# A change to a kernel

A Trainium2 kernel in raw Bass for eight cores. Each change is traced through the code before it is run; then its result is given, and at the end why.

## The inputs

From the reference program:

~~~python
kernel_name = 'mk_dlrm_tower_d1_rec_r8_1a91f6'
~~~

The reference program's inputs, by name, type and shape, before any split over the cores:

~~~text
dense_ctx: float32 [2048, 16]
ids: int32 [2048, 32]
tbl_0: float32 [1000, 256]
tbl_1: float32 [12500, 256]
tbl_2: float32 [1250, 256]
tbl_3: float32 [12500, 256]
tbl_4: float32 [1000, 256]
tbl_5: float32 [1000, 256]
tbl_6: float32 [1000, 256]
tbl_7: float32 [1000, 256]
tbl_8: float32 [12500, 256]
tbl_9: float32 [1250, 256]
tbl_10: float32 [1000, 256]
tbl_11: float32 [1250, 256]
tbl_12: float32 [1000, 256]
tbl_13: float32 [1250, 256]
tbl_14: float32 [1250, 256]
tbl_15: float32 [12500, 256]
tbl_16: float32 [1250, 256]
tbl_17: float32 [12500, 256]
tbl_18: float32 [1250, 256]
tbl_19: float32 [1250, 256]
tbl_20: float32 [12500, 256]
tbl_21: float32 [1000, 256]
tbl_22: float32 [12500, 256]
tbl_23: float32 [12500, 256]
tbl_24: float32 [1250, 256]
tbl_25: float32 [1000, 256]
tbl_26: float32 [1250, 256]
tbl_27: float32 [1250, 256]
tbl_28: float32 [1250, 256]
tbl_29: float32 [1000, 256]
tbl_30: float32 [1000, 256]
tbl_31: float32 [1000, 256]
W_top1: float32 [512, 512]
b_top1: float32 [512]
W_top2: float32 [512, 256]
b_top2: float32 [256]
W_top3: float32 [256, 1]
~~~

## The kernel

This version passes the check below.

~~~python
from contextlib import ExitStack
import concourse.bass as bass
from concourse import mybir
from concourse.alu_op_type import AluOpType as ALU
NCORES = 8
P = 128
NFIELD = 32
NDIM = 256
NCHUNK = NDIM // P
NDENSE = 16
NSLOT = P // NFIELD
NPAIR = NFIELD * (NFIELD - 1) // 2
NCLASS = 2
NROW = NFIELD // NCLASS
SKEW = NFIELD + NCLASS
RUN = SKEW // 2
NPICK = P
SIZES = (16, 16, 16, 8, 8)
PARTS = ((0, 1), (2,), (3,), (4,))
PAIR = 2 * NFIELD
UNIT = 2
SINGLES = 2
ROUND = 4
RING = 16
AHEAD = 4
LOAD_BEHIND = (1, 4)
NHID = (4, 512, 256)
BATCH_BEFORE_DOTS = {"pick": 2}
BATCH_AFTER_DOTS = {"turn": 0, "features": 4}
LATE_BATCH_BEFORE_DOTS = {"pick": 2, "features": 7}
LATE_BATCH_AFTER_DOTS = {"turn": 0}
PART_BEFORE_DOTS = {"score": 12}
PART_AFTER_DOTS = {"layer1a": 4, "layer1b": 6, "flip": 8, "layer2": 10, "layer3": 14}
TILED_BEFORE_DOTS = {"score": 10}
TILED_AFTER_DOTS = {"layer1a": 4, "layer1b": 4, "flip": 6, "layer2": 8, "layer3": 12}
def pair_rows():
    rows = []
    for start in range(0, (NPAIR + NDENSE) // NCLASS, NPICK):
        for a in range(NCLASS):
            for feature in range(start, start + NPICK):
                n, k = divmod(feature, RUN)
                row, field = divmod(SKEW * n + k + 1, NFIELD)
                i, j = sorted((NCLASS * row + a, field))
                rows.append(NPAIR + n if i == j else i * (NFIELD - 1) - i * (i - 1) // 2 + j - i - 1)
    return rows
def batches():
    return [(sum(SIZES[:b]), n) for b, n in enumerate(SIZES)]
def part_ranges():
    starts = [first for first, n in batches()]
    return [(starts[p[0]], sum(SIZES[b] for b in p)) for p in PARTS]
def plan(ngroup):
    sizes = [UNIT] * ((ngroup - SINGLES) // UNIT) + [1] * SINGLES
    units = [(sum(sizes[:u]), n) for u, n in enumerate(sizes)]
    rounds = [(first, ROUND) for first in range(0, ngroup - ROUND, ROUND)] + [(ngroup - ROUND, ROUND - 1), (ngroup - 1, 1)]
    ends = [first + n for first, n in batches()]
    part_ends = [first + n for first, n in part_ranges()]
    last, last_part = len(ends) - 1, len(part_ends) - 1
    def stages_at(unit, of_batch, of_late_batch, of_part, of_tiled_part):
        first, n = unit
        at = [(stage, b) for b in range(last)
              for stage, after in (of_batch if b < last - 1 else of_late_batch).items()
              if first < ends[b] + after <= first + n]
        at += [(stage, p) for p in range(last_part - 1)
               for stage, after in (of_part if len(PARTS[p]) > 1 else of_tiled_part).items()
               if first < part_ends[p] + after <= first + n]
        return at
    stages = []
    for u, unit in enumerate(units):
        stages.append(("rows", u))
        stages += stages_at(unit, BATCH_BEFORE_DOTS, LATE_BATCH_BEFORE_DOTS, PART_BEFORE_DOTS,
                            TILED_BEFORE_DOTS)
        stages += [("dots", w) for w in (u - 1, u) if w >= 0 and (sum(units[w]) in ends) == (w == u)]
        stages += stages_at(unit, BATCH_AFTER_DOTS, LATE_BATCH_AFTER_DOTS, PART_AFTER_DOTS,
                            TILED_AFTER_DOTS)
    stages.append(("finish", last_part))
    return units, rounds, stages
def dlrm_tower(nc, early, table, consts, out):
    fp32 = mybir.dt.float32
    int32 = mybir.dt.int32
    uint32 = mybir.dt.uint32
    ACT = mybir.ActivationFunctionType
    ngroup = early.shape[1] - P - 1
    units, rounds, stages = plan(ngroup)
    batch = batches()
    nbatch, nunit = len(batch), len(units)
    last = nbatch - 1
    K1, nhid1, nhid2 = NHID
    M1 = nhid1 // P
    NHALF = K1 // NCLASS
    assert NHALF == 2 and NROW == NDENSE
    part = part_ranges()
    npart = len(part)
    last_part = npart - 1
    part_of = {b: p for p, of in enumerate(PARTS) for b in of}
    samples = [n * NSLOT for first, n in part]
    tiles = [P // n for n in samples]
    outs1 = [nhid1 // t for t in tiles]
    outs2 = [nhid2 // t for t in tiles]
    assert all(n * t == P for n, t in zip(samples, tiles))
    NXP = 2
    HALF_ROWS = NROW // NHALF
    unit_of_end = {first + n: u for u, (first, n) in enumerate(units)}
    round_ending = {unit_of_end[first + n]: r for r, (first, n) in enumerate(rounds)}
    round_of = {g: r for r, (first, n) in enumerate(rounds) for g in range(first, first + n)}
    batch_of = {g: b for b, (first, n) in enumerate(batch) for g in range(first, first + n)}
    ctx = ExitStack()
    with ctx:
        def sb(name, shape, dt=fp32):
            return ctx.enter_context(nc.sbuf_tensor(name, shape, dt))
        def pb(name, shape):
            return ctx.enter_context(nc.psum_tensor(name, shape, fp32))
        def sem(name):
            return ctx.enter_context(nc.semaphore(name))
        early_sb = sb("early_sb", [P, ngroup + 1 + P], int32)
        places_sb = early_sb[:, 0:ngroup + 1]
        ident = early_sb[:, ngroup + 1:].bitcast(fp32)
        row_of = sb("row_of", [P, ngroup], int32)
        rows = sb("rows", [P, ngroup, NDIM])
        rows_t = sb("rows_t", [P, RING, NCHUNK, P])
        dots = [sb(f"dots{b}", [P, NROW, NFIELD]) for b in range(nbatch)]
        square = [sb(f"square{b}", [P, 1 + NROW * SKEW]) for b in range(nbatch)]
        feat = sb("feat", [P, nbatch, NROW * RUN])
        consts_sb = sb("consts_sb", list(consts.shape))
        ncap = 1 + nbatch * NROW
        small_sizes = sorted({n for n in samples if n < P})
        widths = [ncap, M1, nhid2, nhid2, K1 * nhid1, M1 * nhid2]
        for n in small_sizes:
            widths += [nhid1 * n // P, nhid2 * n // P, nhid2 * n // P, n]
        starts = [sum(widths[:i]) for i in range(len(widths) + 1)]
        fields = [consts_sb[:, left:right] for left, right in zip(starts, starts[1:])]
        cap_dense, bias1_t, bias2, weight3, w1_flat, w2_flat = fields[0:6]
        small_parts = {n: fields[6 + 4 * i:10 + 4 * i] for i, n in enumerate(small_sizes)}
        w1_sb = w1_flat.rearrange("p (k n) -> p k n", n=nhid1)
        w2_sb = w2_flat.rearrange("p (k n) -> p k n", n=nhid2)
        feat_t = sb("feat_t", [P, K1, ngroup * NSLOT])
        sum1 = [sb(f"sum1_{p}", [P, outs1[p]]) for p in range(npart)]
        hid1 = [sb(f"hid1_{p}", [P, outs1[p]]) for p in range(npart)]
        weighed = [sb(f"weighed{p}", [P, outs2[p]]) for p in range(npart)]
        part_score = sb("part_score", [P, npart])
        y_row = sb("y_row", [1, ngroup * NSLOT])
        xp = [pb(f"xp{i}", [P, UNIT, NCHUNK, P]) for i in range(NXP)]
        gp = [pb(f"gp{i}", [P, ROUND * P]) for i in range(2)]
        mlp = [pb(f"mlp{i}", [P, nhid1]) for i in range(4)]
        early_loaded = sem("early_loaded")
        consts_loaded = sem("consts_loaded")
        row_of_ready = sem("row_of_ready")
        gathered = [sem(f"gathered{u}") for u in range(nunit)]
        transposed = sem("transposed")
        rows_t_act = sem("rows_t_act")
        rows_t_dve = sem("rows_t_dve")
        multiplied = sem("multiplied")
        dots_act = sem("dots_act")
        dots_dve = sem("dots_dve")
        turned = sem("turned")
        feat_ready = sem("feat_ready")
        first_ready = sem("first_ready")
        feat_transposed = sem("feat_transposed")
        feat_t_ready = sem("feat_t_ready")
        layer1_done = sem("layer1_done")
        sum1_ready = sem("sum1_ready")
        flipped = sem("flipped")
        hid1_ready = sem("hid1_ready")
        layer2_done = sem("layer2_done")
        part_score_ready = sem("part_score_ready")
        layer3_done = sem("layer3_done")
        y_ready = sem("y_ready")
        y_stored = sem("y_stored")
        def features_psum(b, h):
            return (xp[0][:, 0, 0, :], mlp[3][:, 0:P])[h] if b == last else mlp[1 + 2 * h][:, 0:P]
        def layer1_psum(p):
            return gp[0][:, 0:outs1[p]] if p == last_part else mlp[0][:, 0:outs1[p]]
        def flip_psum(p):
            return xp[0][:, 0, 0, 0:outs1[p]] if p == last_part else mlp[1][:, 0:outs1[p]]
        def layer2_psum(p):
            return xp[1][:, 0, 0, 0:outs2[p]] if p == last_part else mlp[2][:, 0:outs2[p]]
        def layer3_psum(p):
            return gp[1][0:1, 0:samples[p]] if p == last_part else mlp[3][0:1, 0:samples[p]]
        def sample_range(first, n):
            return slice(first * NSLOT, (first + n) * NSLOT)
        def rows_t_taken(engine, u):
            if u % 2 == 0:
                engine.wait_ge(rows_t_act, u // 2 + 1)
            else:
                engine.wait_ge(rows_t_dve, u // 2 + 1)
        def rows_t_at(u):
            first, n = units[u]
            return rows_t[:, first % RING:first % RING + n, :, :]
        def round_dots(r, slot):
            q = slice(NFIELD * slot, NFIELD * (slot + 1))
            first, n = rounds[r]
            b = batch_of[first]
            start = first - batch[b][0]
            block = gp[r % 2][q, 0:n * P].rearrange("p (g f) -> p g f", f=P)[:, :, q]
            return dots[b][q, start:start + n, :], block
        def rounds_upto(b):
            return sum(batch_of[first] <= b for first, n in rounds)
        def y_place(p):
            return y_row[0:1, sample_range(*part[p])]
        block = ctx.enter_context(nc.Block())
        @block.sync
        def _(sp):
            sp.dma_start(early_sb[:, :], early).then_inc(early_loaded, 16)
            sp.wait_ge(y_ready, npart)
            sp.dma_start(out.rearrange("b w -> w b"), y_row[:, :]).then_inc(y_stored, 16)
            sp.wait_ge(y_stored, 16)
        @block.gpsimd
        def _(pool):
            pool.wait_ge(row_of_ready, 1)
            for u, (first, n) in enumerate(units):
                if u >= AHEAD:
                    pool.wait_ge(transposed, u - AHEAD + 1)
                for g in range(first, first + n):
                    pool.indirect_dma_start(
                        out=rows[:, g, :], out_offset=None, in_=table[:, :],
                        in_offset=bass.IndirectOffsetOnAxis(ap=row_of[:, g:g + 1].bitcast(uint32), axis=0),
                    ).then_inc(gathered[u], 16)
                if u in LOAD_BEHIND:
                    size = P // len(LOAD_BEHIND)
                    piece = slice(LOAD_BEHIND.index(u) * size, (LOAD_BEHIND.index(u) + 1) * size)
                    pool.dma_start(consts_sb[piece, :], consts[piece, :], single_packet=True).then_inc(consts_loaded, 16)
        @block.tensor
        def _(pe):
            def transpose_rows(u):
                first, n = units[u]
                pe.wait_ge(gathered[u], 16 * n)
                if u >= NXP:
                    rows_t_taken(pe, u - NXP)
                for h in range(n):
                    for c in range(NCHUNK):
                        done = nc.tensor.transpose(xp[u % NXP][:, h, c, :], rows[:, first + h, c * P:(c + 1) * P],
                                                   ident[:, :])
                done.then_inc(transposed, 1)
            def multiply_rows(u):
                first, n = units[u]
                rows_t_taken(pe, u)
                r = round_of[first]
                start = rounds[r][0]
                if first == start and r >= 2:
                    pe.wait_ge(dots_act, r - 1)
                    pe.wait_ge(dots_dve, r - 1)
                for g in range(first, first + n):
                    step = PAIR if batch_of[g] == last else P
                    for c in range(NCHUNK):
                        for q in range(0, P, step):
                            x = rows_t[:, g % RING, c, q:q + step]
                            at = (g - start) * P + q
                            done = nc.tensor.matmul(gp[r % 2][q:q + step, at:at + step], x, x,
                                                    start=(c == 0), stop=(c == NCHUNK - 1))
                if u in round_ending:
                    done.then_inc(multiplied, 1)
            def transpose_features(b, h):
                pe.wait_ge(feat_ready, b * NHALF + h + 1)
                pe.wait_ge(first_ready, b * NHALF + h + 1)
                if h == 0 and b > 0:
                    pe.wait_ge(feat_t_ready, b * NHALF)
                if h == 0 and b < last and part_of[b] > 0:
                    pe.wait_ge(y_ready, part_of[b])
                nc.tensor.transpose(features_psum(b, h), feat[:, b, h * NPICK:(h + 1) * NPICK],
                                    ident[:, :]).then_inc(feat_transposed, 1)
            def layer1_chunk(p, k):
                if k % NCLASS == 0:
                    pe.wait_ge(feat_t_ready, PARTS[p][-1] * NHALF + k // NCLASS + 1)
                n = samples[p]
                for j in range(tiles[p]):
                    done = nc.tensor.matmul(layer1_psum(p)[j * n:(j + 1) * n, :], feat_t[:, k, sample_range(*part[p])],
                                            w1_sb[:, k, j * outs1[p]:(j + 1) * outs1[p]],
                                            start=(k == 0), stop=(k == K1 - 1))
                if k == K1 - 1:
                    done.then_inc(layer1_done, 1)
            def flip(p):
                pe.wait_ge(sum1_ready, p + 1)
                for c in range(outs1[p] // P):
                    at = slice(c * P, (c + 1) * P)
                    done = nc.tensor.transpose(flip_psum(p)[:, at], sum1[p][:, at], ident[:, :])
                done.then_inc(flipped, 1)
            def layer2_bias(p):
                n = samples[p]
                for j in range(tiles[p]):
                    q = j * n
                    nc.tensor.matmul(layer2_psum(p)[q:q + n, :], ident[:, q:q + 1].broadcast_to([P, n]),
                                     bias2 if n == P else small_parts[n][1], start=True, stop=False)
            def layer2_chunks(p, chunks):
                n = samples[p]
                if 0 in chunks:
                    pe.wait_ge(hid1_ready, p + 1)
                for k in chunks:
                    had, c = divmod(k, M1 // tiles[p])
                    for j in range(tiles[p]):
                        done = nc.tensor.matmul(layer2_psum(p)[j * n:(j + 1) * n, :],
                                                hid1[p][:, c * P + had * n:c * P + (had + 1) * n],
                                                w2_sb[:, k, j * outs2[p]:(j + 1) * outs2[p]],
                                                start=False, stop=(k == M1 - 1))
                if M1 - 1 in chunks:
                    done.then_inc(layer2_done, 1)
            def layer3(p):
                pe.wait_ge(part_score_ready, p + 1)
                n = samples[p]
                nc.tensor.matmul(layer3_psum(p), part_score[:, p:p + 1], ident[:, :] if n == P else small_parts[n][3],
                                 start=True, stop=True).then_inc(layer3_done, 1)
            def finish(p):
                before = p - 1
                for k in range(K1):
                    layer1_chunk(before, k)
                for h in range(NHALF):
                    transpose_features(last, h)
                flip(before)
                for k in range(K1):
                    layer1_chunk(p, k)
                layer2_bias(before)
                layer2_chunks(before, range(0, M1 // 2))
                flip(p)
                layer2_bias(p)
                layer2_chunks(before, range(M1 // 2, M1))
                layer2_chunks(p, range(M1))
                layer3(before)
                layer3(p)
            pe.wait_ge(early_loaded, 16)
            for stage, at in stages:
                if stage == "rows":
                    transpose_rows(at)
                elif stage == "dots":
                    multiply_rows(at)
                elif stage == "features":
                    if at == 0:
                        pe.wait_ge(consts_loaded, 16 * len(LOAD_BEHIND))
                    for h in range(NHALF):
                        transpose_features(at, h)
                elif stage == "layer1a":
                    for k in range(0, K1 // 2):
                        layer1_chunk(at, k)
                elif stage == "layer1b":
                    for k in range(K1 // 2, K1):
                        layer1_chunk(at, k)
                elif stage == "flip":
                    flip(at)
                elif stage == "layer2":
                    layer2_bias(at)
                    layer2_chunks(at, range(M1))
                elif stage == "layer3":
                    layer3(at)
                elif stage == "finish":
                    finish(at)
        @block.scalar
        def _(act):
            def take_rows_t(u):
                if u % 2 == 0:
                    n = units[u][1]
                    act.wait_ge(transposed, u + 1)
                    nc.scalar.copy(rows_t_at(u), xp[u % NXP][:, 0:n, :, :]).then_inc(rows_t_act, 1)
            def take_dots(u):
                if u in round_ending:
                    r = round_ending[u]
                    act.wait_ge(multiplied, r + 1)
                    for slot in (0, 1):
                        done = nc.scalar.copy(*round_dots(r, slot))
                    done.then_inc(dots_act, 1)
            def pick(b):
                skewed = square[b][:, 2:2 + (NROW - 1) * SKEW].rearrange("p (r s) -> p r s", s=SKEW)
                run = feat[:, b, :].rearrange("p (r k) -> p r k", k=RUN)
                for h in range(NHALF):
                    act.wait_ge(turned, b * NHALF + h + 1)
                    r = slice(h * HALF_ROWS, min((h + 1) * HALF_ROWS, NROW - 1))
                    nc.scalar.copy(run[:, r, 1:], skewed[:, r, 0:RUN - 1]).then_inc(feat_ready, 1)
            def take_flip(p):
                act.wait_ge(flipped, p + 1)
                if samples[p] == P:
                    for c in range(M1):
                        at = slice(c * P, (c + 1) * P)
                        done = nc.scalar.activation(hid1[p][:, at], flip_psum(p)[:, at], ACT.Relu,
                                                    bias=bias1_t[:, c:c + 1])
                else:
                    done = nc.scalar.activation(hid1[p][:, :], flip_psum(p), ACT.Relu)
                done.then_inc(hid1_ready, 1)
            def take_layer3(p):
                act.wait_ge(layer3_done, p + 1)
                nc.scalar.copy(y_place(p), layer3_psum(p)).then_inc(y_ready, 1)
            def finish(p):
                pick(last)
                take_flip(p - 1)
                take_flip(p)
                take_layer3(p - 1)
                take_layer3(p)
            for stage, at in stages:
                if stage == "rows":
                    take_rows_t(at)
                elif stage == "dots":
                    take_dots(at)
                elif stage == "pick":
                    pick(at)
                elif stage == "flip":
                    take_flip(at)
                elif stage == "layer3":
                    take_layer3(at)
                elif stage == "finish":
                    finish(at)
        @block.vector
        def _(dve):
            def take_rows_t(u):
                if u % 2 == 1:
                    n = units[u][1]
                    dve.wait_ge(transposed, u + 1)
                    nc.vector.tensor_copy(rows_t_at(u), xp[u % NXP][:, 0:n, :, :]).then_inc(rows_t_dve, 1)
            def take_dots(u):
                if u in round_ending:
                    r = round_ending[u]
                    dve.wait_ge(multiplied, r + 1)
                    for slot in (2, 3):
                        done = nc.vector.tensor_copy(*round_dots(r, slot))
                    done.then_inc(dots_dve, 1)
            def turn(b):
                dve.wait_ge(dots_act, rounds_upto(b))
                dve.wait_ge(dots_dve, rounds_upto(b))
                if b == 0:
                    dve.wait_ge(consts_loaded, 16 * len(LOAD_BEHIND))
                for h in range(NHALF):
                    i = slice(h * NFIELD // NHALF, (h + 1) * NFIELD // NHALF)
                    nc.vector.transpose(
                        square[b][:, i.start * NROW:i.stop * NROW].rearrange("p (i g) -> p i g", g=NROW),
                        dots[b][:, :, i].rearrange("p g i -> p i g")).then_inc(turned, 1)
                skewed = square[b][:, 1:].rearrange("p (r s) -> p r s", s=SKEW)
                run = feat[:, b, :].rearrange("p (r k) -> p r k", k=RUN)
                for h in range(NHALF):
                    dve.wait_ge(turned, b * NHALF + h + 1)
                    r = slice(h * HALF_ROWS, (h + 1) * HALF_ROWS)
                    at = 1 + b * NROW
                    nc.vector.scalar_tensor_tensor(run[:, r, 0], skewed[:, r, 0], cap_dense[:, 0:1],
                                                   cap_dense[:, at + r.start:at + r.stop],
                                                   ALU.min, ALU.add).then_inc(first_ready, 1)
            def take_features(b, h):
                n = batch[b][1]
                dve.wait_ge(feat_transposed, b * NHALF + h + 1)
                mine = feat_t[:, h * NCLASS:(h + 1) * NCLASS, sample_range(*batch[b])]
                every = features_psum(b, h).rearrange("p (s a g) -> p a s g", a=NCLASS, g=NROW)
                nc.vector.tensor_copy(mine.rearrange("p a (s g) -> p a s g", g=n),
                                      every[:, :, :, 0:n]).then_inc(feat_t_ready, 1)
            def take_layer1(p):
                dve.wait_ge(layer1_done, p + 1)
                if samples[p] == P:
                    done = nc.vector.tensor_copy(sum1[p][:, :], layer1_psum(p))
                else:
                    done = nc.vector.tensor_tensor(sum1[p][:, :], layer1_psum(p), small_parts[samples[p]][0], ALU.add)
                done.then_inc(sum1_ready, 1)
            def take_score(p):
                dve.wait_ge(layer2_done, p + 1)
                nc.vector.scalar_tensor_tensor(weighed[p][:, :], layer2_psum(p), 0.0,
                                               weight3 if samples[p] == P else small_parts[samples[p]][2],
                                               ALU.max, ALU.mult,
                                               accum_out=part_score[:, p:p + 1]).then_inc(part_score_ready, 1)
            def finish(p):
                turn(last)
                take_layer1(p - 1)
                for h in range(NHALF):
                    take_features(last, h)
                take_layer1(p)
                take_score(p - 1)
                take_score(p)
            dve.wait_ge(early_loaded, 16)
            nc.vector.tensor_tensor(row_of[:, :], places_sb[:, 0:ngroup],
                                    places_sb[:, ngroup:].broadcast_to([P, ngroup]), ALU.add).then_inc(row_of_ready, 1)
            for b, (first, n) in enumerate(batch):
                if n < NROW:
                    nc.vector.memset(dots[b][:, n:, :], 0.0)
            for stage, at in stages:
                if stage == "rows":
                    take_rows_t(at)
                elif stage == "dots":
                    take_dots(at)
                elif stage == "turn":
                    turn(at)
                elif stage == "features":
                    for h in range(NHALF):
                        take_features(at, h)
                elif stage == "layer1b":
                    take_layer1(at)
                elif stage == "score":
                    take_score(at)
                elif stage == "finish":
                    finish(at)
def kernel(**inputs):
    import numpy as np
    import concourse.bacc as bacc
    from concourse.bass_utils import run_bass_kernel_spmd
    x = {name: np.asarray(a) for name, a in inputs.items()}
    tables = [x[f"tbl_{n}"] for n in range(NFIELD)]
    samples = x["ids"].shape[0] // NCORES
    groups = batches()
    starts = np.cumsum([0] + [t.shape[0] for t in tables[:-1]]).astype(np.int32)
    def by_partition(a):
        return np.ascontiguousarray(a.reshape(-1, P, a.shape[1]).transpose(1, 0, 2))
    b1, b2, w3 = x["b_top1"], x["b_top2"], x["W_top3"]
    small = [b1.reshape(-1, P).T, np.tile(b2.reshape(1, -1), (P, 1)), np.tile(w3.reshape(1, -1), (P, 1))]
    tiled = []
    for s in sorted({n * NSLOT for first, n in part_ranges() if n * NSLOT < P}):
        tiles = P // s
        tiled += [np.repeat(a.reshape(tiles, -1), s, axis=0) for a in (b1, b2, w3)]
        tiled.append(np.tile(np.eye(s, dtype=np.float32), (tiles, 1)))
    table = np.concatenate(tables, axis=0)
    shared = [np.concatenate(small, axis=1).astype(np.float32)]
    shared += [by_partition(a).reshape(P, -1) for a in (x["W_top1"][pair_rows()], x["W_top2"])]
    eye = np.eye(P, dtype=np.float32).view(np.int32)
    in_maps = []
    for c in range(NCORES):
        ids, dense = [], np.zeros((NSLOT, NCLASS, NROW, 1 + len(groups) * NDENSE), np.float32)
        dense[:, 0, :, 0] = np.finfo(np.float32).max
        for b, (first, n) in enumerate(groups):
            own = slice(c * samples + first * NSLOT, c * samples + (first + n) * NSLOT)
            ids.append(x["ids"][own].reshape(NSLOT, n, NFIELD).transpose(0, 2, 1).reshape(P, n))
            dense[:, 1, 0:n, 1 + b * NDENSE:1 + (b + 1) * NDENSE] = x["dense_ctx"][own].reshape(NSLOT, n, NDENSE)
        places = np.concatenate(ids + [np.tile(starts, NSLOT)[:, None]], axis=1)
        in_maps.append({"early": np.concatenate([places, eye], axis=1), "table": table,
                        "consts": np.concatenate([dense.reshape(P, -1), *shared, *tiled], axis=1)})
    nc = bacc.Bacc("TRN2", target_bir_lowering=False, num_devices=NCORES)
    aps = {name: nc.dram_tensor(name, a.shape, mybir.dt.from_np(a.dtype), kind="ExternalInput").ap()
           for name, a in in_maps[0].items()}
    out = nc.dram_tensor("y", (samples, 1), mybir.dt.float32, kind="ExternalOutput").ap()
    dlrm_tower(nc, aps["early"], aps["table"], aps["consts"], out)
    r = run_bass_kernel_spmd(nc, in_maps, core_ids=list(range(NCORES)))
    return np.concatenate([r.results[c]["y"] for c in range(NCORES)], axis=0)
~~~

## The check

Each version is built for the chip and then run in the instruction-level simulator with its race detector on. The run must end, and the outputs must be finite and agree with the reference within bounds. A version can fail by a data race, a semaphore race, a deadlock, NaN or inf, wrong values, a read of memory that it has not written, or a refusal by the build. The simulator fills memory that was never written with NaN and refuses most reads of bytes that still belong to an earlier tile.

## Change 1, to the kernel above

~~~diff
--- before.py
+++ after.py
@@ -20,7 +20,7 @@
 PAIR = 2 * NFIELD
 UNIT = 2
 SINGLES = 2
-ROUND = 4
+ROUND = 8
 RING = 16
 AHEAD = 4
 LOAD_BEHIND = (1, 4)
@@ -51,7 +51,8 @@
 def plan(ngroup):
     sizes = [UNIT] * ((ngroup - SINGLES) // UNIT) + [1] * SINGLES
     units = [(sum(sizes[:u]), n) for u, n in enumerate(sizes)]
-    rounds = [(first, ROUND) for first in range(0, ngroup - ROUND, ROUND)] + [(ngroup - ROUND, ROUND - 1), (ngroup - 1, 1)]
+    rounds = [(first, ROUND) for first in range(0, ngroup - ROUND, ROUND)]
+    rounds += [(ngroup - 8, 4), (ngroup - 4, 3), (ngroup - 1, 1)]
     ends = [first + n for first, n in batches()]
     part_ends = [first + n for first, n in part_ranges()]
     last, last_part = len(ends) - 1, len(part_ends) - 1
@@ -140,7 +141,7 @@
         y_row = sb("y_row", [1, ngroup * NSLOT])
         xp = [pb(f"xp{i}", [P, UNIT, NCHUNK, P]) for i in range(NXP)]
         gp = [pb(f"gp{i}", [P, ROUND * P]) for i in range(2)]
-        mlp = [pb(f"mlp{i}", [P, nhid1]) for i in range(4)]
+        mlp = [pb(f"mlp{i}", [P, nhid1]) for i in range(2)]
         early_loaded = sem("early_loaded")
         consts_loaded = sem("consts_loaded")
         row_of_ready = sem("row_of_ready")
@@ -166,15 +167,15 @@
         y_ready = sem("y_ready")
         y_stored = sem("y_stored")
         def features_psum(b, h):
-            return (xp[0][:, 0, 0, :], mlp[3][:, 0:P])[h] if b == last else mlp[1 + 2 * h][:, 0:P]
+            return xp[0][:, 0, 0, :] if b == last and h == 0 else mlp[1][:, h * P:(h + 1) * P]
         def layer1_psum(p):
             return gp[0][:, 0:outs1[p]] if p == last_part else mlp[0][:, 0:outs1[p]]
         def flip_psum(p):
-            return xp[0][:, 0, 0, 0:outs1[p]] if p == last_part else mlp[1][:, 0:outs1[p]]
+            return xp[0][:, 0, 0, 0:outs1[p]] if p == last_part else mlp[0][:, 0:outs1[p]]
         def layer2_psum(p):
-            return xp[1][:, 0, 0, 0:outs2[p]] if p == last_part else mlp[2][:, 0:outs2[p]]
+            return xp[1][:, 0, 0, 0:outs2[p]] if p == last_part else mlp[1][:, NHALF * P:NHALF * P + outs2[p]]
         def layer3_psum(p):
-            return gp[1][0:1, 0:samples[p]] if p == last_part else mlp[3][0:1, 0:samples[p]]
+            return gp[1][0:1, 0:samples[p]] if p == last_part else mlp[0][0:1, 0:samples[p]]
         def sample_range(first, n):
             return slice(first * NSLOT, (first + n) * NSLOT)
         def rows_t_taken(engine, u):
@@ -253,13 +254,13 @@
                 pe.wait_ge(first_ready, b * NHALF + h + 1)
                 if h == 0 and b > 0:
                     pe.wait_ge(feat_t_ready, b * NHALF)
-                if h == 0 and b < last and part_of[b] > 0:
-                    pe.wait_ge(y_ready, part_of[b])
                 nc.tensor.transpose(features_psum(b, h), feat[:, b, h * NPICK:(h + 1) * NPICK],
                                     ident[:, :]).then_inc(feat_transposed, 1)
             def layer1_chunk(p, k):
                 if k % NCLASS == 0:
                     pe.wait_ge(feat_t_ready, PARTS[p][-1] * NHALF + k // NCLASS + 1)
+                if k == 0 and 0 < p < last_part:
+                    pe.wait_ge(y_ready, p)
                 n = samples[p]
                 for j in range(tiles[p]):
                     done = nc.tensor.matmul(layer1_psum(p)[j * n:(j + 1) * n, :], feat_t[:, k, sample_range(*part[p])],
@@ -428,7 +429,7 @@
                                                    ALU.min, ALU.add).then_inc(first_ready, 1)
             def take_features(b, h):
                 n = batch[b][1]
-                dve.wait_ge(feat_transposed, b * NHALF + h + 1)
+                dve.wait_ge(feat_transposed, b * NHALF + (h + 1 if b == last else NHALF))
                 mine = feat_t[:, h * NCLASS:(h + 1) * NCLASS, sample_range(*batch[b])]
                 every = features_psum(b, h).rearrange("p (s a g) -> p a s g", a=NCLASS, g=NROW)
                 nc.vector.tensor_copy(mine.rearrange("p a (s g) -> p a s g", g=n),
~~~

### Trace

1. Hunks in order.
   - `ROUND` goes from 4 to 8.
   - `plan` lists the rounds differently, with a tail of 4, 3 and 1 groups. This touches `gp`, `multiplied`, `dots_act` and `dots_dve`.
   - `mlp` shrinks from four tensors to two, and `gp` doubles through `ROUND * P`.
   - `features_psum`, `flip_psum`, `layer2_psum` and `layer3_psum` are remapped. `mlp[0]` holds layer 1, flip and layer 3; `mlp[1]` holds features in columns 0:256 and layer 2 from column 256.
   - `transpose_features` loses its `y_ready` wait, and `layer1_chunk` gains one at `k == 0`.
   - `take_features` waits for both halves, except in the last batch.

2. Space in PSUM. Each `xp` is 2·2·128 fp32 = 2048 bytes, each `gp` is 1024 fp32 = 4096 bytes, and each `mlp` is 2048 bytes. The sum is 4096 + 8192 + 4096 = 16384 bytes, exactly the 16 KiB of a partition. The order xp, gp, mlp leaves every tensor on a bank edge if placed in sequence. Each `gp` spans two banks.

3. Rounds with `ngroup` = 64. `range(0, 56, 8)` gives seven rounds of 8 for groups 0 to 55, then (56,4), (60,3), (63,1), ten in all. Batch ends are 16, 32, 48, 56, 64, so no round crosses a batch. Unit ends are 2, 4, ..., 62, 63, 64, so 8, 16, ..., 56, 60, 63 and 64 are all keys of `unit_of_end`. `rounds_upto` gives 2, 4, 6, 7, 10.

4. Does any dots matmul cross a bank? `at = (g - start) * P + q` is at most 7·128 = 896 with width 128, and for step 64 it is a 64-wide piece inside a 128-column block. Blocks 0 to 3 lie in the first bank and 4 to 7 in the second. Each block opens and closes its accumulation before the next group begins, so a later clear of bits harms nothing. The read in `round_dots` spans two banks in one instruction; the Trainium skill's advanced-details page states that trn2 allows one instruction to read several PSUM banks. ACT takes slots 0 and 1 and DVE slots 2 and 3, which are different quadrants.

5. Reuse of `gp`. Round r ≥ 2 waits `dots_act` and `dots_dve` at r - 1, which is round r - 2 in the same tensor. Round 2 waits 1; round 7 (`gp[1]`) waits 6; round 9 (`gp[1]`) waits 8. The first units start at groups 16, 56 and 63, so `first == start` triggers. The final part's layer 1 uses `gp[0]`, last read for round 8. It follows the last features, which follow `turn(last)`, whose waits are 10 on both counters. That covers `gp[1]` for layer 3 too.

6. Stage order on PE, from the offsets:
   - features 0 at unit 9; features 1 and layer1a of part 0 at 17; layer1b at 18; flip 0 at 19; layer 2 of part 0 at 20; layer 3 at 22.
   - features 2 and all of layer 1 for part 1 at 25; flip 1 at 26; layer 2 at 27; layer 3 at 29.
   - features 3 at unit 31, then `finish`.

7. Can the two feature halves collide in `mlp[1]`? Half 1 is written by PE while DVE might read half 0 in the same bank. For b = 1 the DVE wait is 1·2 + 2 = 4, so both transposes have completed. PE does not wait for DVE between halves, so no cycle arises. In batch 4 the halves sit in `xp[0]` and `mlp[1]`, and waits 9 and 10 suffice. The next batch's half 0 waits `feat_t_ready` at 2b, covering its overwrite.

8. Features against layer 2 in `mlp[1]`, same bank. `layer2_bias` has no wait of its own. Could it write while DVE still reads features? PE has already passed `layer1_chunk(p, 2)`, waiting `PARTS[p][-1] * NHALF + 2`: 4 before part 0's bias and 6 before part 1's. In `finish`, part 2's bias comes after `layer1_chunk(3, 2)`, which waits 10, so the last half 1 has been read.

9. The other direction: features overwriting while `take_score` reads. Features 2 (unit 25) follows `layer3(0)` at unit 22, which waits `part_score_ready` 1. Features 3 (unit 31) follows `layer3(1)` at 29, which waits 2. The removed `y_ready` wait guarded layer 3 in `mlp[3]`; that output has moved to `mlp[0]`, so features no longer need it.

10. Open accumulation and cleared bits. A feature transpose could clear layer 2's bits in `mlp[1]`. For parts 0 and 1 bias and chunks are one stage, with no feature transpose between. In `finish`, between the halves of part 2's chunks only `flip(3)` in `xp[0]` and `layer2_bias(3)` in `xp[1]` run. Part 0's layer 1 is split over units 17 and 18, and nothing else writes `mlp[0]` there.

11. Life of `mlp[0]`. Layer 1 of part 0 fills columns 0:512; DVE copies it; `flip(0)` waits `sum1_ready` 1. ACT reads the flip; `layer2_chunks` waits `hid1_ready` 1 before `layer3(0)` overwrites. ACT reads that, and part 1's layer 1 waits `y_ready` 1. Part 1 repeats with 2, 2; part 2's layer 1 waits `y_ready` 2, then `flip(2)` waits `sum1_ready` 3 and `layer3(2)` follows `hid1_ready` 3. The last layer 3 goes to `gp[1]`, so ACT may read `mlp[0]` meanwhile.

12. Can the new wait lock up? Part 1's layer 1 on PE at unit 25 needs ACT's `take_layer3(0)` from stage 22, which needs only PE's stage 22. In `finish`, `y_ready` 2 comes from ACT's stage 29, ahead of its own `finish`. The dots waits are fewer and keep the same stage order. No cycle shows.

13. Shapes. Part sizes are 128, 64, 32, 32 samples, so `outs2` is 256, 128, 64, 64, and 256 + 256 = 512 fits the bank exactly. `outs1` of 512 fits `mlp[0]`. Feature half 1 is columns 128:256, clear of layer 2. The last-batch rearrange still sees 128 columns as 4·2·16.

14. Forecast: no fault was found. The riskiest new access is `layer2_bias` writing the bank that DVE reads for features; `pe.wait_ge(feat_t_ready, PARTS[p][-1] * NHALF + k // NCLASS + 1)` at k = 2 closes it. The reverse is closed by `pe.wait_ge(part_score_ready, p + 1)`. The remaining doubt is builder handling of a two-bank `gp`. A pass is expected.

Verdict before the run: it passes the check (chance of passing: 90 in 100).

### Result

The version passed the check.

## Why change 1 passed

A near version failed with a data race:

~~~text
PsumBankConflict: PSUM bank conflict (core 0): DVE READ(mlp1) and the earlier PE WRITE(mlp1) both use PSUM bank 7, partitions 0-31, and nothing orders them: the earlier instruction is PE instruction #78 and engine DVE is only synchronized with PE instructions through #77.
Prior Instruction I-396 :  PE Matmult wait:S[first_ready]>=2 out=[dt.float32@mlp1_set+128:[[512, 128], [1, 128]]] in=[dt.float32@early_sb_set+65:[[193, 128], [1, 128]], dt.float32@feat_set+128:[[1360, 128], [1, 128]]] start_tensor_calc=True stop_tensor_calc=True is_transpose=True tile_size=(128, 128) tile_position=(0, 0)  update:S[feat_transposed]++1
[cut]
~~~

From that version to this one:

~~~diff
--- before.py
+++ after.py
@@ -430,5 +430,5 @@
             def take_features(b, h):
                 n = batch[b][1]
-                dve.wait_ge(feat_transposed, b * NHALF + h + 1)
+                dve.wait_ge(feat_transposed, b * NHALF + (h + 1 if b == last else NHALF))
                 mine = feat_t[:, h * NCLASS:(h + 1) * NCLASS, sample_range(*batch[b])]
                 every = features_psum(b, h).rearrange("p (s a g) -> p a s g", a=NCLASS, g=NROW)
~~~

The most breakable place is `mlp[1]`. Both halves of a feature transpose now land in this one bank, in columns 0:128 and 128:256, whereas the kernel before the change put them in `mlp[1]` and `mlp[3]`. PE issues half 1 without waiting for DVE to read half 0.

The line that holds it is `dve.wait_ge(feat_transposed, b * NHALF + (h + 1 if b == last else NHALF))`: DVE's read of half 0 starts only when both transposes have completed. The last batch may keep `h + 1`, since its half 0 is in `xp[0]`.

The near version has `b * NHALF + h + 1` there. Its message shows that wait falling short: the PE write is a transpose to `mlp1_set+128` waiting `first_ready` 2, which is batch 0's half 1, and DVE is synchronized only through the PE instruction before it. The count 1 covers half 0 alone. The columns differ, yet the bank and partitions 0-31 are shared. The Trainium skill's PSUM page states the rule: two engines on one bank and quadrant collide even at disjoint columns.

The other overwrites in the bank are ordered by `feat_t_ready` before `layer2_bias` and before the next batch's half 0, and by `part_score_ready` before later features.

The trace in hindsight. The forecast was right. Step 7 decided it: it asked whether half 1's write can meet DVE's read of half 0 and closed it with the wait of `NHALF`, the very line in which the near version differs. Its example, 1·2 + 2 = 4 for batch 1, recounts correctly. Steps 8 and 9 close layer 2 against features in both directions; the counts 4, 6, 10 and 1, 2 hold. Step 11's `mlp[0]` chain and the sum of 16384 bytes in step 2 also hold.

One sentence of step 7 is false as worded: "PE does not wait for DVE between halves". Half 1 waits for DVE's `first_ready`, as `wait:S[first_ready]>=2` in the message shows. That count comes from `turn(b)`, which DVE runs before `take_features`, so the conclusion that no cycle arises still holds. 

The result settles step 14's doubt about the builder and a two-bank `gp`. It does not settle the chip's behaviour on a read across banks, which rests on the page cited in step 4.

To carry over. When two PSUM outputs that had separate banks are packed into one, check that the reader of the first waits for the write of the second as well, or that this write waits for that read: disjoint columns do not keep two engines apart in one bank and quadrant.
